# A change to a kernel

A Trainium2 kernel in raw Bass. Each change is traced through the code before it is run; then its result is given, and at the end why.

## The inputs

From the reference program:

~~~python
kernel_name = 'mk_decoder_postln_d1_seqx_r8_5a9664'
~~~

The reference program's inputs, by name, type and shape:

~~~text
x: float32 [64, 64, 128]
ctx_1024: float32 [64, 64, 128]
L0_attn_mask: bool [4, 256]
L0_attn_W_qk: float32 [128, 1024]
L0_attn_W_v: float32 [128, 128]
L0_attn_W_out: float32 [128, 128]
L0_attn_b_out: float32 [128]
L0_attn_conv: float32 [8, 21]
L0_xattn_w_igate: float32 [4, 384]
L0_xattn_b_igate: float32 [4]
L0_xattn_w_fgate: float32 [4, 384]
L0_xattn_b_fgate: float32 [4]
L0_xattn_ln_weight: float32 [128]
L0_ffn_shared_up: float32 [1, 128, 512]
L0_ffn_shared_down: float32 [1, 512, 128]
L0_ffn_routed_up: float32 [8, 128, 512]
L0_ffn_routed_down: float32 [8, 512, 128]
L0_ffn_router_w: float32 [128, 8]
~~~

## The kernel

This version passes the check below. Parts that the changes do not touch are left out, as marked.

~~~python
import concourse.bass as bass
from concourse import mybir
from contextlib import ExitStack
F32 = mybir.dt.float32
F32R = mybir.dt.float32r
BF16 = mybir.dt.bfloat16
I32 = mybir.dt.int32
ALU = mybir.AluOpType
ACT = mybir.ActivationFunctionType
AX = mybir.AxisListType
P = 128
B, S, D = 64, 64, 128
NT = B * S // P
GT = 4
NG = NT // GT
W = GT * P
H, DQ = 8, 64
DV = D // H
MAXPOS = 10
NH, DH = 4, 32
FF, E = 512, 8
# ... lines 22 to 31 left out
ROW = D + 2
GATE, DEST = D, D + 1
# ... lines 34 to 52 left out
def spread(ap, shape):
    return ap.unsqueeze(len(shape) - 1).broadcast_to(shape)
def decoder_layer(nc, x, ctx_in, w_qk, w_v, w_out, b_out, conv, w_ig, b_ig, w_fg, b_fg, ln_w,
                  sh_up, sh_down, ro_up, ro_down, router_w, out):
    es = ExitStack()
    def sb(name, shape, dt=F32):
        return es.enter_context(nc.sbuf_tensor(name, shape, dt))
# ... lines 60 to 65 left out
    ctx_tok = ctx_in.rearrange("(t a) s d -> (a s) t d", a=2)
    out_tok = out.rearrange("(t a) s d -> (a s) t d", a=2)
    conv_pad = nc.dram_tensor("conv_pad", (H, P), F32, kind="Internal").ap()
    slots = nc.dram_tensor("slots", (E * REG + FILL_TILES * P, ROW), F32, kind="Internal").ap()
    routed = nc.dram_tensor("routed", (2 * B * S + DUMP * P, D), F32, kind="Internal").ap()
    tkr = sb("tkr", [P, NT, ROW])
    tok = tkr[:, :, 0:D]
    x2T = sb("x2T", [P, NT * P])
    total_in = sb("total_in", [P, NT, D])
    wup = sb("wup", [P, E * FF])
    wdn = sb("wdn", [P, E * FC * D])
    sup = sb("sup", [P, FF])
    sdn = sb("sdn", [P, FC, D])
    ident = sb("ident", [P, P])
# ... lines 80 to 82 left out
    bout = sb("bout", [P, D])
    wv = sb("wv", [P, D])
    wo = sb("wo", [P, D])
    wq_hi = sb("wq_hi", [P, H, D], F32R)
    wq_lo = sb("wq_lo", [P, H, D], F32R)
    xT_hi = [sb(f"xT_hi{n}", [P, W], F32R) for n in range(2)]
    xT_lo = [sb(f"xT_lo{n}", [P, W], F32R) for n in range(2)]
    cpad = sb("cpad", [H, P])
    cin = sb("cin", [H, 2 * MAXPOS + 1])
    bias = sb("bias", [P, H, S])
    gw = sb("gw", [2 * NH, 3 * D])
# ... lines 94 to 98 left out
    lnw = sb("lnw", [P, D])
# ... lines 100 to 110 left out
    probT = sb("probT", [P, GT * P])
    vblk = sb("vblk", [P, GT * 8, 2, DV + 1])
    rden = sb("rden", [P, GT, H])
    o = sb("o", [P, D])
    oT = sb("oT", [P, P])
    res = sb("res", [P, GT, D])
    stats = sb("stats", [P, GT, 6])
# ... lines 118 to 124 stand in the diff
    cT = [sb(f"cT{n}", [P, W]) for n in range(2)]
    qblk = [sb(f"qblk{n}", [P, 2 * GT, NH, S]) for n in range(2)]
    vals = [sb(f"vals{n}", [P, GT, NH, DH + 1]) for n in range(2)]
    fpre = sb("fpre", [P, P])
    flog = sb("flog", [P, P])
    logf = sb("logf", [P, P])
    cumf = sb("cumf", [P, P])
# ... lines 132 to 149 left out
    hst = [sb(f"hst{n}", [P, GT * NH, DH]) for n in range(2)]
    nsq = sb("nsq", [P, GT * NH])
    hsq = sb("hsq", [P, GT * NH, DH])
    hlw = sb("hlw", [P, GT * NH, DH])
# ... lines 154 to 196 left out
    yr = [rh[0][:, :, :, :].rearrange("p a h s -> p (a h s)")[:, n * D:(n + 1) * D] for n in range(4)]
    xrT = cT[0][:, 0:2 * P].rearrange("p (a d) -> p a d", a=2)
    wst = [a[:, :, :].rearrange("p a b -> p (a b)") for a in (decay, cmat)]
    wst_hi, wst_lo = ([w[:, 4 * q:4 * q + 4, :].rearrange("p a b -> p (a b)") for q in range(2)] for w in (wq_hi, wq_lo))
    xp_hi, xp_lo = ([w[1][:, q * 2 * P:(q + 1) * 2 * P] for q in range(2)] for w in (xT_hi, xT_lo))
    x2_hi, x2_lo = ([w[:, 4 * n:4 * n + 4, :].rearrange("p a b -> p (a b)") for n in range(2)] for w in (wq_hi, wq_lo))
    sup_hi, sup_lo = xT_hi[0], xT_lo[0]
# ... lines 204 to 219 stand in the diff
    ld_y = [sem(f"ld_y{n}") for n in range(NG)]
    scat = [sem(f"scat{n}") for n in range(NR)]
    def g4(t):
        return bass.ds(t, GT)
    SH_BANK = [0, 1, 7, 3]
    FIN_BANK = [4, 5, 0, 1, 2, 3, 6, 7]
    A_TILES = [(3, g + 1) for g in range(NG - 3)] + [(4, NG - 2), (0, NG - 2), (4, NG - 1)]
    D_TILES = [(1, g + 1) for g in range(NG - 3)] + [(0, NG - 3), (4, NG - 2), (0, NG - 2)]
    def total(t):
        g, k = t // GT, t % GT
        return bank[FIN_BANK[g]][:, k * D:(k + 1) * D]
    def x_bank(g):
# ... lines 232 to 237 stand in the diff
    @block.sync
    def _(sp):
        def load_x(g):
            r = slice(g * GT, g * GT + GT)
            if g > 1:
                sp.wait_ge(s["ld_tok"], 16 * (g - 1))
            sp.dma_start(tok[:, r, :], x_tok[:, r, :]).then_inc(s["ld_tok1" if g == 1 else "ld_tok"], 16)
        sp.dma_start(cin[:, :], conv).then_inc(s["ld_conv"], 16)
        load_x(0)
        sp.dma_start(wqk, w_qk).then_inc(s["ld_wqk"], 16)
        load_x(1)
        sp.dma_start(gw[0:NH, :], w_ig).then_inc(s["ld_gw"], 16)
        sp.dma_start(gw[NH:2 * NH, :], w_fg).then_inc(s["ld_gw"], 16)
        for dst, src in ((bi[:, :], bass.AP(tensor=b_ig.tensor, offset=0, ap=[[0, P // NH], [1, NH], [1, 1]])),
                         (bf[:, :], bass.AP(tensor=b_fg.tensor, offset=0, ap=[[0, P // NH], [1, NH], [1, 1]])),
                         (rw[:, :], router_w),
# ... lines 254 to 261 stand in the diff
        sp.wait_ge(s["pre_ok"], 1)
        for n in range(FILL_TILES // DUMP):
            rows = slice(E * REG + n * DUMP * P, E * REG + (n + 1) * DUMP * P)
            if n > 0:
                sp.wait_ge(s["pr_ps"], 2 * n)
            sp.dma_start(slots[rows, :].rearrange("(b p) r -> p b r", p=P), prefill[:, :, :]).then_inc(s["st_out"], 16)
        sp.dma_start(sup[:, :], sh_up[0]).then_inc(s["ld_sh"], 16)
        sp.dma_start(sdn[:, :, :], sh_down[0].rearrange("(c p) h -> p c h", p=P)).then_inc(s["ld_sh"], 16)
        sp.dma_start(wdn[:, :].rearrange("p (e c h) -> p e c h", e=E, c=FC),
# ... lines 271 to 278 stand in the diff
            if g > 0:
                sp.wait_ge(s["tk_ok"], 16 * g)
            sp.dma_start(tk1[:, r, 0:D], tok[:, r, :]).then_inc(s["tk_ok"], 16)
        for g in range(5):
            context(g)
        sp.wait_ge(s["iota_ok"], 1)
        sp.dma_start(wup[:, :].rearrange("p (e f) -> p e f", e=E), ro_up.rearrange("e h f -> h e f")).then_inc(s["ld_wup"], 16)
        for g in range(NG):
# ... lines 287 to 312 left out
        for e in range(E):
            row = sp.value_load(padi[0:1, e:e + 1], min_val=0, max_val=E * REG - P)
            sp.dma_start(slots[bass.ds(row, P), :], slots[E * REG + e * P:E * REG + e * P + P, :]).then_inc(s["st_pad"], 16)
        sp.wait_ge(s["toff_ok"], 2)
        sp.wait_ge(scat[NR - 2], 16 * 2 * RT)
        pair_loop(PAIRS[0] // NP, PAIRS[1] // NP)
        sp.wait_ge(s["toff_ok"], 3)
        sp.wait_ge(scat[NR - 1], 16 * 2 * RT)
# ... lines 321 to 327 stand in the diff
            sp.wait_ge(sc_y[n], 16 * len(range(n, SLOT_TILES, 4)))
        for g in range(NG):
            r = slice(g * GT, g * GT + GT)
            if g >= 2:
                sp.wait_ge(ld_y[max(g - 3, 0)], 32)
            for k, y in enumerate((y0, y1)):
                sp.dma_start(y[:, r, :], routed[k * B * S:(k + 1) * B * S, :].rearrange("(p t) d -> p t d", t=NT)[:, r, :])\
                    .then_inc(ld_y[g], 16)
        for g in range(NG):
            r = slice(g * GT, g * GT + GT)
            sp.wait_ge(s["fina_ok"], A_TILES[g][1])
            sp.wait_ge(s["find_ok"], D_TILES[g][1])
            sp.dma_start(out_tok[:, r, :], fin[:, r, :]).then_inc(s["st_fin"], 16)
        sp.wait_ge(s["st_fin"], 16 * NG)
    @block.gpsimd
    def _(pool):
        st = Steps(pool, s["const_p"])
        def x_lo(g, q):
# ... lines 346 to 349 left out
            pool.tensor_tensor(xT_lo[q][:, :], xTp[q][:, :], xT_hi[q][:, :], ALU.subtract).then_inc(s["xlo_ok"], 1)
        def bias_in(g):
            r = g4(g * GT) if not isinstance(g, int) else slice(g * GT, g * GT + GT)
            pool.wait_ge(s["ld_attn"], 16 * 3)
            pool.wait_ge(s["xT_ps"], g + 1)
            pool.tensor_tensor(tok[:, r, :], tok[:, r, :], bout[:, :].unsqueeze(1).broadcast_to([P, GT, D]), ALU.add)\
                .then_inc(s["tokb_ok"], 1)
        st(pool.memset(ident[:, :], 0.0))
        st(pool.affine_select(out=ident[:, :], in_=ident[:, :], compare_op=ALU.not_equal, fill=1.0,
# ... lines 359 to 365 left out
        st(pool.memset(cen[:, :], -1.0 / DH))
        for h in range(NH):
            v = cen[:, h * DH:(h + 1) * DH]
            st(pool.affine_select(out=v, in_=v, compare_op=ALU.is_ge, fill=0.0, base=-h * DH, pattern=[[0, DH]], channel_multiplier=1))
            st(pool.affine_select(out=v, in_=v, compare_op=ALU.is_ge, fill=0.0, base=(h + 1) * DH - 1, pattern=[[0, DH]], channel_multiplier=-1))
        st(pool.tensor_tensor(cen[:, :], cen[:, :], ident[:, :], ALU.add))
# ... lines 372 to 384 left out
        for q in range(2):
            pool.memset(qblk[q][:, :, :, :], 0.0).then_inc(s["qzero_ok"], 1)
# ... lines 387 to 390 left out
        mst = Steps(pool, s["mask_ok"])
        key = ident[:, :].rearrange("p (i r) -> p i r", i=GT)[:, :, HR // 2:HR]
        tiles = [P, 2 * GT, GT, HR // 2]
        for q in range(2):
            mst(pool.tensor_copy(al[q][:, :, :, :].rearrange("p k a (i r) -> p (k a) i r", i=GT),
                                 key.unsqueeze(1).broadcast_to(tiles)))
        for a in range(2):
            mst(pool.tensor_scalar(drop_s[:, a, :].rearrange("p (i r) -> p i r", i=GT), key, BIG, None, ALU.mult))
        mst(pool.tensor_scalar(drop_s[:, :, 0], drop_s[:, :, 0], -BIG, None, ALU.add))
        pool.wait_ge(s["gw_ok"], 1)
        mst(pool.tensor_scalar(emul[:, :], onlymask[:, :], -1.0, None, ALU.add))
        mst(pool.tensor_scalar(row[:, NH:2 * NH], row[:, NH:2 * NH], onlymask[:, 0:1], None, ALU.add))
        for q in range(2):
            for k in range(GT):
                r = slice(k * HR, k * HR + 2 * NH)
                mst(pool.tensor_scalar(al[q][r, k, :, :], al[q][r, k, :, :], a_add[r, 0:1], None, ALU.add))
        pool.wait_ge(s["ld_small"], 16 * 4)
        mst(pool.tensor_scalar(onlymask[:, :], onlymask[:, :], -2.0 * BIG, None, ALU.mult))
        mst(pool.tensor_tensor(bi[:, :], bi[:, :], onlymask[:, :], ALU.add))
        def weighted(g):
            pool.wait_ge(s["h_ok"], 2 * g + 2)
            if g > 0:
                pool.wait_ge(s["res1_ok"], g)
# ... lines 414 to 419 stand in the diff
            if n % (2 * GT) == 0:
                pool.wait_ge(s["slot_ok"], g // 2 + 1)
                pool.wait_ge(s["tk_ok"], 16 * (g + 1))
            pool.indirect_dma_start(slots, bass.IndirectOffsetOnAxis(ap=slot[:, k, t:t + 1], axis=0),
# ... lines 424 to 430 stand in the diff
            pool.wait_ge(s["u_ps"], GT * 5 + 1)
            scatter(2)
            pool.wait_ge(s["dd_ps"], GT * 5 + 4)
            scatter(3)
            pool.wait_ge(s["u_ps"], GT * 5 + 2)
            scatter(4)
            pool.wait_ge(s["lg_ps"], 4)
            scatter(5)
            pool.wait_ge(s["u_ps"], GT * 5 + 4)
            scatter(6)
        def in_seventh():
            g, first = 6, 7
# ... lines 443 to 449 stand in the diff
            pool.wait_ge(s["dd_ps"], GT * g + 4)
            scatter(first + 3)
            pool.wait_ge(s["lg_ps"], g - 1)
            scatter(first + 4)
            pool.wait_ge(s["u_ps"], GT * g + 4)
            scatter(first + 5)
        def in_last():
            g, first = NG - 1, 13
            pool.wait_ge(s["dd_ps"], GT * g + 1)
            scatter(first)
            weighted(g - 1)
            pool.wait_ge(s["dd_ps"], GT * g + 2)
            scatter(first + 1)
            pool.wait_ge(s["dd_ps"], GT * g + 3)
            scatter(first + 2)
            pool.wait_ge(s["u_ps"], GT * g + 1)
            scatter(first + 3)
            pool.wait_ge(s["dd_ps"], GT * g + 4)
            scatter(first + 4)
            pool.wait_ge(s["u_ps"], GT * g + 2)
# ... lines 470 to 472 left out
            pool.wait_ge(s["u_ps"], GT * g + 4)
# ... lines 474 to 482 left out
            pool.wait_ge(s["shd_ps"], g)
            scatter(first + 3)
        pool.wait_ge(s["s_ps"], NT)
        pool.iota(tk1[:, :, :].bitcast(I32)[:, :, DEST], [[1, NT]], base=B * S, channel_multiplier=NT).then_inc(s["iota_ok"], 1)
        pool.wait_ge(s["iota_ok"], 1)
        pool.wait_ge(s["igsteps"], 4)
        pool.wait_ge(s["mask_ok"], N_MASK)
# ... lines 490 to 497 stand in the diff
        weighted(NG - 1)
        first = IN_B
        pool.wait_ge(s["shu_ps"], FC + 2)
        scatter(first)
        pool.wait_ge(s["x2T_ps"], NG - 1)
        scatter(first + 1)
        pool.wait_ge(s["shu_ps"], FC + FC)
# ... lines 505 to 531 left out
    def _(act):
# ... lines 533 to 565 left out
        def turned_x(g):
            act.wait_ge(s["x1T_ps"], g + 1)
            act.activation(xTp[g % 2][:, :], x_bank(g)[:, :], ACT.Copy).then_inc(s["x1T_ok"], 1)
        def turned_ctx(g):
            act.wait_ge(s["cT_ps"], g + 1)
            act.activation(cT[g % 2][:, :], c_bank(g)[:, :], ACT.Copy).then_inc(s["cT_ok"], 1)
        def queries(g, h):
            r = slice(h * DH, (h + 1) * DH)
# ... lines 574 to 580 stand in the diff
            act.wait_ge(s["g_ps"], g + 1)
            act.activation(flog[:, :], bank[7][:, 0:P], ACT.Abs, bias=bf[:, 0:1]).then_inc(s["fabs_ok"], 1)
            act.activation(fpre[:, :], bank[7][:, 0:P], ACT.Identity, bias=bf[:, 0:1])
            act.wait_ge(s["fabs_ok"], g + 1)
            act.activation(flog[:, :], flog[:, :], ACT.Exp, scale=-1.0).then_inc(s["fexp_ok"], 1)
            act.wait_ge(s["fexp_ok"], g + 1)
            act.activation(flog[:, :], flog[:, :], ACT.Ln, bias=1.0).then_inc(s["flog_ok"], 1)
        def maxima(g):
# ... lines 589 to 594 left out
        def group_a(g, q, more, turn=True, first=False, front=False):
# ... lines 596 to 619 left out
            if front:
                act.wait_ge(s["qzero_ok"], 2)
# ... lines 622 to 630 left out
            if front:
                values(0)
# ... lines 633 to 641 left out
        act.dma_start(wv[:, :], w_v).then_inc(s["ld_attn"], 16)
        act.dma_start(wo[:, :], w_out).then_inc(s["ld_attn"], 16)
        act.dma_start(bout[:, :], bass.AP(tensor=b_out.tensor, offset=0, ap=[[0, P], [1, D]])).then_inc(s["ld_attn"], 16)
        act.wait_ge(s["xT_ps"], 1)
        act.activation(xT_hi[0][:, :], bank[7][:, :], ACT.Copy).then_inc(s["xhi_ok"], 1)
        act.wait_ge(s["ld_wqk"], 16)
# ... lines 648 to 683 left out
        def decays(g, k):
            act.wait_ge(s["dd_ps"], GT * g + k + 1)
            act.activation(decay[:, k % 2, :], bank[3 + k % 2][:, 256:512], ACT.Exp).then_inc(s["decay_ok"], 1)
        def heads_of(j):
            return bank[5 + j][:, 0:264].rearrange("p (n d) -> p n d", d=DH + 1)[:, :, 0:DH]
        def heads_keep(g):
# ... lines 690 to 692 left out
            for j in range(2):
                act.activation(hst[g % 2][:, 8 * j:8 * j + 8, :], heads_of(j), ACT.Copy).then_inc(s["h_ok"], 1)
        def squares(g):
            for j in range(2):
                act.activation(hsq[:, 8 * j:8 * j + 8, :], heads_of(j), ACT.Square).then_inc(s["hsq_ok"], 1)
            act.activation(nsq[:, :], nrm[:, :, :].rearrange("p k h -> p (k h)"), ACT.Square, scale=LN_EPS ** 0.5,
                           bias=neps[:, 0:1]).then_inc(s["nsq_ok"], 1)
        def rsqrt_h(g):
            act.wait_ge(s["hva_ok"], g + 1)
            act.activation(hln[:, :], hva[:, :], ACT.Ln).then_inc(s["hln_ok"], 1)
            act.wait_ge(s["hln_ok"], g + 1)
            act.activation(hrs[:, :], hln[:, :], ACT.Exp, scale=-0.5).then_inc(s["hrs_ok"], 1)
        def rsqrt_x(g):
            rsqrt(s["mv1_ok"], GT * g + GT, mv[:, :, 1], lnv[:, :], s["lnv1_ok"], rstd[:, :], s["rstd1_ok"], g + 1)
        def group_b(g):
            now, before, last = 0 <= g < NG, 0 <= g - 1 < NG, 0 <= g - 2 < NG
            after, second = 0 <= g + 1 < NG, 0 <= g + 2 < NG
# ... lines 710 to 717 left out
            if before:
                squares(g - 1)
            if last:
                rsqrt_x(g - 2)
            if now:
                decays(g, 1)
            if after:
# ... lines 725 to 731 stand in the diff
                decays(g, 2)
            if g == NG - 1:
                shared_gelu(0, [0, 1])
                act.preload_act_table_set("natural_log_exp_and_others")
            if after:
                queries(g + 1, 2)
                queries(g + 1, 3)
# ... lines 739 to 742 left out
            if after:
# ... lines 744 to 762 left out
        act.wait_ge(s["st_out"], 16 * (FILL_TILES // DUMP))
        turned_x(1)
        group_b(0)
        act.wait_ge(s["ld_sh"], 32)
# ... lines 767 to 814 left out
        act.wait_ge(s["ld_wup"], 16)
# ... lines 816 to 828 left out
        def last_rstd(g):
            r = slice(g * GT, g * GT + GT)
            act.wait_ge(s["mv2_ok"], GT * g + GT)
            act.activation(lnf[:, r], mvf[:, r, 1], ACT.Ln, bias=eps[:, 0:1]).then_inc(s["lnv2_ok"], 1)
            act.wait_ge(s["lnv2_ok"], g + 1)
            act.activation(rstdf[:, r], lnf[:, r], ACT.Exp, scale=-0.5).then_inc(s["rstd2_ok"], 1)
        def last_act(g):
# ... lines 836 to 838 left out
            m.then_inc(s["fina_ok"], 1)
# ... lines 840 to 846 left out
    def _(pe):
        mm = pe.matmul
        def warm(n):
            for _ in range(n):
                mm(bank[4][:, 0:P], ident[:, :], ident[:, :], start=True, stop=True)
        def filler(b, n):
            for _ in range(n):
                mm(bank[b][:, 0:P], ident[:, :], ident[:, :], start=True, stop=True)
        def x_turn(g):
            if g == 0:
                pe.wait_ge(s["ld_tok"], 16)
            if g == 1:
                pe.wait_ge(s["ld_tok1"], 16)
                pe.wait_ge(s["xT_ok"], 1)
            if g >= 2:
                pe.wait_ge(s["ld_tok"], 16 * g)
                pe.wait_ge(s["v_ok"], 2 * (g - 1))
            for k in range(GT):
                m = pe.transpose(bank[7][:, k * P:(k + 1) * P], tok[:, g * GT + k, :], ident[:, :])
# ... lines 866 to 875 left out
        def proj(g, k):
            pe.wait_ge(s["oT_ok"], GT * g + k + 1)
            mm(bank[2 + k % 2][:, 264:264 + D], oT[:, :], wo[:, :], start=True, stop=True).then_inc(s["pr_ps"], 1)
        def out_turn(g, k):
            pe.wait_ge(s["o_ok"], GT * g + k + 1)
            pe.transpose(bank[2 + k % 2][:, 136:136 + P], o[:, :], ident[:, :]).then_inc(s["oT_ps"], 1)
# ... lines 882 to 894 left out
        def values(g):
            pe.wait_ge(s["xT_ok"], min(g + 2, NG))
            for k in range(GT):
                for a in range(2):
                    for half in range(2):
                        m = mm(bank[7][half * S:(half + 1) * S, k * P + a * 64:k * P + a * 64 + 64],
                               xTp[g % 2][:, k * P + a * S:k * P + a * S + S],
                               wv[:, :].rearrange("p (j e d) -> p e j d", e=2, d=DV)[:, half],
                               start=True, stop=True)
            m.then_inc(s["v_ps"], 1)
        def prob_turn(g, k):
            pe.wait_ge(s["exp_ok"], GT * g + k + 1)
            pe.wait_ge(s["pT_ok"], GT * g + k + 1)
            for j in range(4):
                m = pe.transpose(bank[6][:, j * P:(j + 1) * P], prob[:, k, j * P:(j + 1) * P], ident[:, :])
# ... lines 910 to 921 left out
        def group_a(g):
            more, first, last = g + 1 < NG, g == 0, g == NG - 1
            scores(g, 0)
            if not first:
                values(g)
# ... lines 927 to 941 left out
            if first:
                pe.wait_ge(s["ld_attn"], 16 * 3)
                values(0)
# ... lines 945 to 971 left out
            prob_turn(g, 2)
            out_turn(g, 1)
            if more:
                z_mm(g + 1, 6)
                z_mm(g + 1, 7)
            if last:
                pe.wait_ge(s["qblk_ok"], NH)
                filler(4, 4)
# ... lines 980 to 990 stand in the diff
                pe.wait_ge(s["qblk_ok"], NH * g)
            pe.wait_ge(s["x1_ok"], GT * g + GT)
            for k in range(GT):
                m = pe.transpose(x_bank(g)[:, k * P:(k + 1) * P], tok[:, g * GT + k, :], ident[:, :])
            m.then_inc(s["x1T_ps"], 1)
        def centred(g):
            for k in range(GT):
                m = mm(c_bank(g)[:, k * P:(k + 1) * P], cT[g % 2][:, k * P:(k + 1) * P], cen[:, :], start=True, stop=True)
            m.then_inc(s["vc_ps"], 1)
        def gates(g):
            pe.wait_ge(s["x1T_ok"], g + 1)
            pe.wait_ge(s["cT_ok"], g + 1)
# ... lines 1003 to 1014 left out
        pe.wait_ge(s["ld_gw"], 32)
        for c in range(3):
            m = pe.transpose(bank[6][:, 8 * c:8 * c + 8], gw[:, c * D:(c + 1) * D], ident[0:8, 0:8])
        m.then_inc(s["gwT_ps"], 1)
        for h in range(H):
# ... lines 1020 to 1024 left out
            if h == 5:
                pe.wait_ge(s["const_p"], 4)
                pe.wait_ge(s["ld_hank"], 16)
                mm(bank[2][:, :], flip[:, :], hankel.rearrange("p h s -> p (h s)"), start=True, stop=True).then_inc(s["hank_ps"], 1)
        pe.wait_ge(s["const_v"], 1)
        pe.wait_ge(s["bias_ok"], 1)
# ... lines 1031 to 1044 left out
        def floors(g):
            pause(pe, s["emx_ok"], g + 1, s["passed_pe"])
            pe.transpose(bank[7][:, 2 * P:3 * P], emx[:, :], ident[:, :]).then_inc(s["fl_ps"], 1)
        def qk(g, k):
            q, t = g % 2, GT * g + k
            if t >= 2:
                pe.wait_ge(s["c_ok"], t - 1)
            if k == 0:
                pe.wait_ge(s["qblk_ok"], NH * g + NH)
                pe.wait_ge(s["al_ok"], g + 1)
                pe.wait_ge(s["rh_ok"], NH * (g + 1))
            bk = bank[3 + k % 2]
            for a in range(2):
                mm(bk[a * S:(a + 1) * S, 0:256], cT[q][:, k * P + a * S:k * P + a * S + S],
                   qblk[q][:, 2 * k + a, :, :], start=True, stop=True)
            for a in range(2):
                m = mm(bk[a * S:(a + 1) * S, 256:512], al[q][:, k, a, :], rh[q][:, a, :, :], start=True, stop=True)
# ... lines 1062 to 1069 stand in the diff
                pe.wait_ge(s["slot_ok"], (g - 3) // 2)
                pe.wait_ge(s["cum_ok"], (g - 3) // 2)
            pause(pe, s["c_ok"], GT * g + k + 1, s["passed_pe"])
            for h in range(NH):
                for a in range(2):
                    r = slice(a * S, (a + 1) * S)
                    c = (k % 2) * 132 + h * 33
                    m = mm(bank[5 + k // 2][r, c:c + 33], cmat[r, k % 2, h * S:(h + 1) * S],
                           vals[q][r, k, h, :], start=True, stop=True)
            m.then_inc(s["u_ps"], 1)
        def x2_turn(g):
# ... lines 1081 to 1083 left out
            for k in range(GT):
                m = pe.transpose(bank[2][:, k * P:(k + 1) * P], tok[:, g * GT + k, :], ident[:, :])
# ... lines 1086 to 1091 left out
        def ranks(r):
            pe.wait_ge(s["hotb_ok"], r + 1)
            if r >= NR - 2:
                pe.wait_ge(s["hsq_ok"], 2 * NG)
# ... lines 1096 to 1115 left out
                mm(u, sup_lo[:, f], x2_hi[g % 2], start=False, stop=False)
                mm(u, sup_hi[:, f], x2_lo[g % 2], start=False, stop=True).then_inc(s["shu_ps"], 1)
        def group_b(g):
            now, last = 0 <= g < NG, 0 <= g - 2 < NG
            after, second = 0 <= g + 1 < NG, 0 <= g + 2 < NG
            if now:
                floors(g)
                qk(g, 0)
# ... lines 1124 to 1133 stand in the diff
            if now:
                qk(g, 2)
                av(g, 0)
            if last:
                x2_turn(g - 2)
            if now:
                qk(g, 3)
# ... lines 1141 to 1149 left out
            if g == NG - 2:
                pe.wait_ge(s["ld_sh"], 32)
# ... lines 1152 to 1154 left out
            if g == NG - 1:
                pe.wait_ge(s["c_ok"], NT - 1)
# ... lines 1157 to 1166 left out
        def sh_down_mm(g):
# ... lines 1168 to 1170 left out
            for k in range(GT):
                for c in range(FC):
                    m = mm(bank[4 + g % 2][:, k * D:(k + 1) * D], shT[g % 2][:, c, k * P:(k + 1) * P], sdn[:, c, :],
                           start=(c == 0), stop=(c == FC - 1))
                m.then_inc(s["shk_ps"] if k < GT - 1 else s["shd_ps"], 1)
        pe.wait_ge(s["c_ok"], NT)
# ... lines 1177 to 1183 left out
        pe.wait_ge(s["hsq_ok"], 2 * NG)
# ... lines 1185 to 1200 left out
        def turn(t):
# ... lines 1202 to 1204 left out
            pe.transpose(bank[t % 2][:, 0:P], xr[t % NX][:, 0:D], ident[:, :]).then_inc(s["xr_ps"], 1)
# ... lines 1206 to 1214 left out
        def down(t, n):
# ... lines 1216 to 1219 left out
            for c in range(FC):
                m = mm(bank[6 + n % 2][:, 0:D], hT[:, n % 2, c * P:(c + 1) * P],
                       wdn[:, bass.ds(e * (FC * D) + c * D, D)], start=(c == 0), stop=(c == FC - 1))
            m.then_inc(s["y_ps"], 1)
        def turn_pair(p, m, i):
            pe.wait_ge(ld_xr[m], 16 * (i + 1))
            for a in range(2):
                if a == 0 and not (isinstance(p, int) and p < 2):
                    pe.wait_ge(s["xrT_ok"], 2 * p - 2)
                pe.transpose(bank[m % 2][:, a * P:(a + 1) * P], xr[2 * m + a][:, 0:D], ident[:, :]).then_inc(s["xr_ps"], 1)
# ... lines 1230 to 1242 left out
        def down_pair(p, q):
            e = expert(p)
            pe.wait_ge(s["hT_ok"], 2 * p + 2)
            for a in range(2):
                if not (isinstance(p, int) and p == 0):
                    pe.wait_ge(s["y_ok"], 2 * p + a - 1)
                for c in range(FC):
                    m = mm(bank[6 + a][:, 0:D], hTp[:, q, c // 2, c % 2, a, :],
                           wdn[:, bass.ds(e * (FC * D) + c * D, D)], start=(c == 0), stop=(c == FC - 1))
# ... lines 1252 to 1259 left out
        def base_in(g):
# ... lines 1261 to 1268 left out
            mm(bank[FIN_BANK[g]][:, :], ident[:, :], total_in[:, g * GT:g * GT + GT, :], start=True, stop=False, skip_group_check=True)
        def sums(g):
            r = slice(g * GT, g * GT + GT)
            pe.wait_ge(ld_y[g], 32)
            mm(bank[FIN_BANK[g]][:, :], ident[:, :], y0[:, r, :], start=False, stop=False, skip_group_check=True)
            mm(bank[FIN_BANK[g]][:, :], ident[:, :], y1[:, r, :], start=False, stop=True, skip_group_check=True).then_inc(s["tot_ps"], 1)
# ... lines 1275 to 1279 left out
        pe.wait_ge(s["ld_wdn"], 16)
# ... lines 1281 to 1307 left out
    def _(dve):
# ... lines 1309 to 1312 left out
        dve.wait_ge(s["ld_conv"], 16)
        lo = S - 1 - MAXPOS
        nn = 2 * MAXPOS + 1
        dve.tensor_copy(cpad[:, lo:lo + nn], cin[:, :]).then_inc(s["cpad_ok"], 1)
        dve.tensor_copy(cpad[:, 0:lo], cin[:, 0:1].broadcast_to([H, lo])).then_inc(s["cpad_ok"], 1)
        dve.tensor_copy(cpad[:, lo + nn:P], cin[:, nn - 1:nn].broadcast_to([H, P - lo - nn])).then_inc(s["cpad_ok"], 1)
# ... lines 1319 to 1325 left out
        tt(xT_lo[0][:, :], bank[7][:, :], xT_hi[0][:, :], ALU.subtract).then_inc(s["xlo_ok"], 1)
        for w in range(2):
            for e in range(2):
                dve.wait_ge(s["wq_ok"], 2 * w + e + 1)
                stt(wq_cut[1][:, w, :, e, :], wqk_cut[:, w, :, e, :], DQ ** -0.5 if w == 0 else 1.0, wq_cut[0][:, w, :, e, :],
                    ALU.mult, ALU.subtract).then_inc(s["wqlo_ok"], 1)
        for q in range(2):
            st(dve.memset(vals[q][:, :, :, DH:DH + 1], 1.0))
# ... lines 1334 to 1338 left out
        dve.wait_ge(s["ld_small"], 16 * 4)
        st(tsc(lnw[:, :], lnw[:, :], 1.0, None, ALU.add))
        dve.wait_ge(s["gwT_ps"], 1)
        st(dve.tensor_copy(gwT[:, :, :], bank[6][:, 0:24].rearrange("p (a b) -> p a b", a=3)))
        st(tt(gwT[:, 1, :], gwT[:, 1, :], gwT[:, 2, :], ALU.add))
# ... lines 1344 to 1348 left out
        st(dve.tensor_reduce(row[:, :], ident[:, :].rearrange("p (k r) -> p r k", k=GT)[:, 0:2 * NH, :], AX.X, ALU.add))
        st(dve.tensor_reduce(a_add[:, :], row[:, NH:2 * NH], AX.X, ALU.add))
        st(tsc(a_add[:, :], a_add[:, :], -1.0, None, ALU.mult))
        st(dve.tensor_reduce(onlymask[:, :], ident[:, :].rearrange("p (i r) -> p i r", i=GT)[:, :, HR // 2:HR], AX.XY, ALU.add))
        dve.sem_inc(s["gw_ok"], 1)
        dve.wait_ge(s["hank_ps"], 1)
        dve.tensor_copy(bias[:, :, :].rearrange("p h s -> p (h s)"), bank[2][:, :]).then_inc(s["bias_ok"], 1)
        dve.wait_ge(s["bias_ok"], 1)
        def layernorm(g, mv_sem, rstd_sem, src, dst, done):
            dve.wait_ge(rstd_sem, g + 1)
            for k in range(GT):
                tsc(dst[:, k, :], src[:, k, :], mv[:, k, 0:1], rstd[:, k:k + 1],
                    ALU.subtract, ALU.mult).then_inc(done, 1)
        def scores(g, k, st):
            dve.wait_ge(s["s_ps"], GT * g + k + 1)
            p3 = prob[:, k, :].rearrange("p (h j) -> p h j", h=H)
            tt(prob[:, k, :].rearrange("p (e x) -> p e x", e=2), pair[:, :, 0:256],
               bias[:, :, :].rearrange("p (e c) j -> p e (c j)", e=2), ALU.add).then_inc(s["read_ok"], 1)
            dve.wait_ge(s["read_ok"], GT * g + k + 1)
            st(dve.tensor_reduce(negmax[:, k, :], p3, AX.X, ALU.max))
            tt(p3, p3, spread(negmax[:, k, :], [P, H, S]), ALU.subtract).then_inc(s["logit_ok"], 1)
        def head_out(g, k, st):
# ... lines 1371 to 1373 left out
            tt(o[:, :].rearrange("p (h d) -> p h d", h=H), u[:, :, 0:DV],
               spread(rden[:, k, :], [P, H, DV]), ALU.mult).then_inc(s["o_ok"], 1)
        def residual(g, k):
# ... lines 1377 to 1379 left out
            tt(res[:, k, :], bank[2 + k % 2][:, 264:264 + D], tok[:, g * GT + k, :], ALU.add).then_inc(s["res_ok"], 1)
            dve.wait_ge(s["res_ok"], GT * g + k + 1 + GT)
            dve.bn_stats(stats[:, k, :], res[:, k, :]).then_inc(s["stat_ok"], 1)
            pause(dve, s["stat_ok"], GT * g + k + 1, s["passed_dve"])
# ... lines 1384 to 1391 left out
        def front_rows(g):
# ... lines 1393 to 1396 left out
            ist(stt(logf[:, :], fpre[:, :], 0.0, flog[:, :], ALU.min, ALU.subtract))
            ist(dve.tensor_tensor_scan(cumf[:, :], keep_s[:, :, :].rearrange("p a s -> p (a s)"), logf[:, :], 0.0,
                                       ALU.mult, ALU.add))
            ist(stt(arow[:, :], bank[7][:, P:2 * P], bi[:, 0:1], cumf[:, :], ALU.add, ALU.subtract))
        def front_max(g):
            if g > 0:
                dve.wait_ge(s["rh_ok"], NH * g)
            ist(dve.tensor_tensor_scan(amax[:, :], drop_s[:, :, :].rearrange("p a s -> p (a s)"), arow[:, :], 0.0,
                                       ALU.add, ALU.max))
            tt(mrow[:, :], cumf[:, :], amax[:, :], ALU.add).then_inc(s["mrow_ok"], 1)
# ... lines 1407 to 1448 left out
        def score(g, k):
            t = GT * g + k
            dve.wait_ge(s["decay_ok"], t + 1)
            if t >= 2:
                dve.wait_ge(s["u_ps"], t - 1)
            stt(cmat[:, k % 2, :], bank[3 + k % 2][:, 0:256], DH ** -0.5, decay[:, k % 2, :],
                ALU.mult, ALU.mult).then_inc(s["c_ok"], 1)
        def normaliser(g):
            dve.wait_ge(s["u_ps"], GT * g + GT)
            dve.wait_ge(s["floor_ok"], g + 1)
            for j in range(2):
                u = bank[5 + j][:, 0:264].rearrange("p (n d) -> p n d", d=DH + 1)
                m = dve.tensor_reduce(nrm[:, 2 * j:2 * j + 2, :].rearrange("p k h -> p (k h)"), u[:, :, DH:DH + 1], AX.X, ALU.max,
# ... lines 1462 to 1465 left out
        def logits_out(g):
            if g >= 2 and g % 2 == 0:
                dve.wait_ge(s["hotb_ok"], g // 2)
            pause(dve, s["lg_ps"], g + 1, s["passed_dve"])
            dve.tensor_copy(lg[:, (g % 2) * GT:(g % 2) * GT + GT, :], bank[2][:, 0:GT * E].rearrange("p (k e) -> p k e", k=GT)).then_inc(s["lg_ok"], 1)
        def variance(g):
            dve.wait_ge(s["hsq_ok"], 2 * g + 2)
            bst(dve.tensor_reduce(hva[:, :], hsq[:, :, :], AX.X, ALU.add))
            dve.wait_ge(s["nsq_ok"], g + 1)
            stt(hva[:, :], hva[:, :], 1.0 / DH, nsq[:, :], ALU.mult, ALU.add).then_inc(s["hva_ok"], 1)
        def residual_b(g):
            dve.wait_ge(s["hrs_ok"], g + 1)
            dve.wait_ge(s["hlw_ok"], g + 1)
            tt(hlw[:, :, :], hlw[:, :, :], spread(hrs[:, :], [P, GT * NH, DH]), ALU.mult).then_inc(s["hn_ok"], 1)
            dve.wait_ge(s["hn_ok"], g + 1)
            h3 = hlw[:, :, :].rearrange("p (k h) d -> p k (h d)", k=GT)
            tt(res[:, :, :], h3, tok[:, g4(g * GT), :], ALU.add).then_inc(s["res1_ok"], 1)
            dve.wait_ge(s["res1_ok"], g + 1)
        def moments_b(g):
# ... lines 1485 to 1487 left out
            pause(dve, s["lnd_ok"], g + 1, s["passed_dve"])
            for k in range(GT):
                dve.bn_aggr(mv[:, k, :], stats[:, k, :]).then_inc(s["mv1_ok"], 1)
        def x2_out(g):
            layernorm(g, s["mv1_ok"], s["rstd1_ok"], res, tok[:, g * GT:g * GT + GT, :], s["x2_ok"])
# ... lines 1493 to 1495 left out
        def route_logits(b):
            dve.wait_ge(s["lg_ok"], 2 * b + 2)
            r(dve.tensor_reduce(m8[:, :], lg[:, :, :], AX.X, ALU.max))
            tt(lg[:, :, :], lg[:, :, :], spread(m8[:, :], full), ALU.subtract).then_inc(s["lmax_ok"], 1)
        def route_choice(b):
# ... lines 1501 to 1504 left out
            r(stt(cand[:, :, :], lg[:, :, :], 1.0, first_expert, ALU.is_equal, ALU.mult))
            r(dve.tensor_reduce(m8[:, :], cand[:, :, :], AX.X, ALU.max))
            r(tt(hot[:, 0, :, :], cand[:, :, :], spread(m8[:, :], full), ALU.is_equal))
            r(dve.tensor_reduce(psum_e[:, :], lg[:, :, :], AX.X, ALU.add))
        def route_second(b):
            r(stt(lg[:, :, :], hot[:, 0, :, :], -2.0, lg[:, :, :], ALU.mult, ALU.add))
            r(dve.tensor_reduce(p2nd[:, :], lg[:, :, :], AX.X, ALU.max))
            r(tt(cand[:, :, :], lg[:, :, :], spread(p2nd[:, :], full), ALU.is_equal))
            r(tt(cand[:, :, :], cand[:, :, :], first_expert, ALU.mult))
            r(dve.tensor_reduce(m8[:, :], cand[:, :, :], AX.X, ALU.max))
        def route_hot(b):
            r(tt(hot[:, 1, :, :], cand[:, :, :], spread(m8[:, :], full), ALU.is_equal))
            tt(hotb[:, :, :], hot[:, 0, :, :], hot[:, 1, :, :], ALU.add).then_inc(s["hotb_ok"], 1)
        def route_gates(b):
            c = slice(b * RT, b * RT + RT)
            r(dve.reciprocal(tkr[:, c, GATE], psum_e[:, :]))
            r(tt(tk1[:, c, GATE], p2nd[:, :], tkr[:, c, GATE], ALU.mult))
        def route_slots(b):
# ... lines 1523 to 1525 left out
            r(tt(sel[:, :, :, :], at[:, 0:RT * E].rearrange("p (t e) -> p t e", e=E).unsqueeze(1).broadcast_to([P, 2, RT, E]),
                 hot[:, :, :, :], ALU.mult))
            dve.tensor_reduce(slot[:, :, b * RT:b * RT + RT], sel[:, :, :, :], AX.X, ALU.max).then_inc(s["slot_ok"], 1)
        def tiles_of(rows, edge):
            r(tt(cnt[:, :], rows, io_reg[:, :], ALU.subtract))
            n = edge.shape[-1]
            r(tt(gt[:, :, 0:n], spread(cnt[:, :], [1, E, n]), edge[:, :].unsqueeze(1).broadcast_to([1, E, n]), ALU.is_gt))
            r(dve.tensor_reduce(ntile[:, :], gt[:, :, 0:n], AX.X, ALU.add))
        def table(lo, n, tau, unit):
            tiles, to = [1, n, E], slice(lo, lo + n)
            r(tt(tcmp[:, 0:n, :], ctile[:, :].unsqueeze(1).broadcast_to(tiles), spread(io_tau[:, 0:n], tiles), ALU.is_le))
            r(dve.tensor_reduce(texp[:, 0:n], tcmp[:, 0:n, :], AX.X, ALU.add))
            r(tsc(texp[:, 0:n], texp[:, 0:n], float(E - 1), None, ALU.min))
            r(dve.tensor_copy(texpi[:, to], texp[:, 0:n]))
            r(tt(tcmp[:, 0:n, :], tcmp[:, 0:n, :], skip[:, :].unsqueeze(1).broadcast_to(tiles), ALU.mult))
            r(dve.tensor_reduce(toff[:, 0:n], tcmp[:, 0:n, :], AX.X, ALU.add))
            r(stt(toff[:, 0:n], tau[:, 0:n], float(unit), toff[:, 0:n], ALU.mult, ALU.add))
            dve.tensor_copy(toffi[:, to], toff[:, 0:n]).then_inc(s["toff_ok"], 1)
        def spend(n, first=False):
            r(tsc(capf[:, 1:E + 1], ctile[:, :], float(n), None, ALU.min))
            if first:
                r(tt(used[:, 0:E], capf[:, 1:E + 1], capf[:, 0:E], ALU.subtract))
            else:
                r(tt(gt[:, :, 0], capf[:, 1:E + 1], capf[:, 0:E], ALU.subtract))
                r(tt(used[:, 0:E], used[:, 0:E], gt[:, :, 0], ALU.add))
        def first_table():
            dve.wait_ge(s["cum_ok"], NR // 2)
            tiles_of(cum[:, NR // 2, :], io_full)
            r(dve.tensor_tensor_scan(ctile[:, :], one8[:, :], ntile[:, :], 0.0, ALU.mult, ALU.add))
            r(tsc(skip[:, :], ntile[:, :], -2.0 * P, float(REG), ALU.mult, ALU.add))
# ... lines 1556 to 1559 left out
        def next_table(n, rows, edge, lo, count, unit):
            tiles_of(rows, edge)
            r(tt(more[:, :], used[:, 1:E + 1], used[:, 0:E], ALU.subtract))
            r(tsc(tau0[:, :], io_tau[:, :], used[:, 0:1], None, ALU.add))
            r(tt(ntile[:, :], ntile[:, :], used[:, 0:E], ALU.subtract))
            r(dve.tensor_tensor_scan(ctile[:, :], one8[:, :], ntile[:, :], 0.0, ALU.mult, ALU.add))
            r(tt(ntile[:, :], more[:, :], ntile[:, :], ALU.subtract))
            r(tsc(skip[:, :], ntile[:, :], float(unit), float(REG), ALU.mult, ALU.add))
# ... lines 1568 to 1573 left out
        def third_table():
            dve.wait_ge(s["cum_ok"], NR)
            dve.tensor_copy(padi[:, :], cum[:, NR, :]).then_inc(s["cnt_ok"], 1)
            next_table(2, cum[:, NR, :], io_full, PAIRS[1], MATES - PAIRS[1], 2 * P)
            spend(MATES - PAIRS[1])
            r(tsc(used[:, 0:E], used[:, 0:E], 2.0, None, ALU.mult))
        def alone_table():
            next_table(3, cum[:, NR, :], io_128, MATES, ALONE, P)
        def base(g):
            dve.wait_ge(s["shd_ps"], g + 1)
# ... lines 1584 to 1589 stand in the diff
            if now:
                score(g, 0)
            if placed:
                route_choice((g - 4) // 2)
            if before and not placed:
# ... lines 1595 to 1600 stand in the diff
                variance(g - 1)
                route_second((g - 4) // 2)
            if after and not placed:
                front_rows(g + 1)
            if now:
                score(g, 2)
            if placed:
                route_hot((g - 4) // 2)
                front_rows(g + 1)
            if after:
# ... lines 1611 to 1615 left out
            if after:
# ... lines 1617 to 1645 left out
        def x2_low(g):
# ... lines 1647 to 1649 left out
            tt(x2_lo[g % 2], x2T[:, g * W:(g + 1) * W], x2_hi[g % 2], ALU.subtract).then_inc(s["xlo_ok"], 1)
        dve.wait_ge(s["const_p"], N_TABLES)
        for g in range(NG):
            group_b(g)
            if g == 2:
                dve.wait_ge(s["xhi_ok"], NG + 1)
                tt(sup_lo[:, :], sup[:, :], sup_hi[:, :], ALU.subtract).then_inc(s["xlo_ok"], 1)
# ... lines 1657 to 1687 left out
        def w_out(t, n):
            e = dve.value_load(texpi[0:1, bass.ds(t - MATES, 1)], min_val=0, max_val=E - 1)
            if t >= 2 * MATES + 2:
                pause(dve, s["up_ps"], t - 1, s["passed_dve"])
            dve.tensor_copy(wst[n % 2], wup[:, bass.ds(e * FF, FF)]).then_inc(s["wst_ok"], 1)
        def y_out(t, n, times):
# ... lines 1694 to 1696 left out
            tsc(yr[n % 4][:, :], bank[6 + n % 2][:, 0:D], xr[n % NX][:, GATE:GATE + 1], None,
                ALU.mult).then_inc(s["y_ok"], 1)
        def w_low(p, q):
            e = dve.value_load(texpi[0:1, bass.ds(p, 1)], min_val=0, max_val=E - 1)
            pause(dve, s["wq_ok"], 5 + p, s["passed_dve"])
            tt(wst_lo[q], wup[:, bass.ds(e * FF, FF)], wst_hi[q], ALU.subtract).then_inc(s["wst_ok"], 2)
        def rows_low(p, q):
            dve.wait_ge(s["xhi_ok"], 2 * NG + 2 + p)
            tt(xp_lo[q], bank[q][:, 0:2 * P], xp_hi[q], ALU.subtract).then_inc(s["xrT_ok"], 2)
# ... lines 1706 to 1717 left out
        dve.wait_ge(s["ld_wup"], 16)
# ... lines 1719 to 1742 left out
        def statistics(g):
            dve.wait_ge(s["tot_ps"], g + 1)
            if g >= 1:
                dve.wait_ge(s["mv2_ok"], GT * g)
# ... lines 1747 to 1749 left out
            pause(dve, s["stat_ok"], NT + g + 1, s["passed_dve"])
            for k in range(GT):
                dve.bn_aggr(mvf[:, g * GT + k, :], stats[:, k, :]).then_inc(s["mv2_ok"], 1)
        def shifts(g):
            r = slice(g * GT, g * GT + GT)
            dve.wait_ge(s["rstd2_ok"], g + 1)
            stt(shift[:, r], mvf[:, r, 0], -1.0, rstdf[:, r], ALU.mult, ALU.mult).then_inc(s["shift_ok"], 1)
        def fourth(g, lo, hi):
            if g != NG - 2:
                dve.wait_ge(s["fina_ok"], A_TILES[g][1])
            for t in range(g * GT + lo, g * GT + hi):
                m = tsc(fin[:, t, :], total(t), mvf[:, t, 0:1], rstdf[:, t:t + 1], ALU.subtract, ALU.mult)
            if hi == GT:
                m.then_inc(s["find_ok"], 1)
# ... lines 1764 to 1770 left out
        dve.wait_ge(s["rstd2_ok"], NG - 1)
# ... lines 1772 to 1793 left out
~~~

## The check

Each version is built for the chip and then run in the instruction-level simulator with its race detector on. The run must end, and the outputs must be finite and agree with the reference within bounds. A version can fail by a data race, a semaphore race, a deadlock, NaN or inf, wrong values, a read of memory that it has not written, or a refusal by the build. The simulator fills memory that was never written with NaN and refuses most reads of bytes that still belong to an earlier tile.

## Change 1, to the kernel above

~~~diff
--- before.py
+++ after.py
@@ -118,7 +118,9 @@
     mv = sb("mv", [P, GT, 2])
     lnv = sb("lnv", [P, GT])
     rstd = sb("rstd", [P, GT])
-    cs = sb("cs", [P, GT, D])
+    cs = [sb(f"cs{n}", [P, GT, D]) for n in range(2)]
+    vsum = sb("vsum", [P, GT * NH])
+    vavg = sb("vavg", [P, GT * NH])
     x1T = sb("x1T", [P, W])
     hankel = probT[0:S, :].rearrange("p (h s) -> p h s", h=H)
     xTp = [xT, x1T]
@@ -204,16 +206,16 @@
     hT = prob[:, 2:4, :]
     hTp = prob[:, :, :].rearrange("p (q b) (c a d) -> p q b c a d", q=2, c=2, a=2)
     y0, y1, fin = (a[:, :].rearrange("p (t d) -> p t d", d=D) for a in (wup, wdn, x2T))
-    names = """ld_tok ld_tok1 ld_wqk ld_conv ld_hank hank_ps bias_ok qzero_ok ld_attn ld_small ld_gw ld_wup ld_wdn ld_sh st_cpad cpad_ok
+    names = """ld_tok ld_tok1 ld_wqk ld_conv ld_hank hank_ps bias_ok qzero_ok ld_attn ld_small ld_gw ld_wup ld_wdn ld_sh cpad_ok
     const_p const_v wq_ok read_ok gwT_ps gw_ok vsteps xT_ps xT_ok xhi_ok xlo_ok
     wqlo_ok z_ps z_ok s_ps v_ps v_ok logit_ok exp_ok pT_ps pT_ok av_ps o_ok oT_ps oT_ok pr_ps
     res_ok stat_ok mv_ok lnv_ok rstd_ok x1_ok asteps cs_ok x1T_ps x1T_ok cT_ps cT_ok g_ps
     vc_ps nrm_ok nsq_ok fabs_ok fexp_ok flog_ok igsteps al_ok rh_ok mrow_ok emx_ok floor_ok qblk_ok
-    vals_ok dd_ps decay_ok c_ok u_ps h_ok hsq_ok hva_ok hn_ok hln_ok hrs_ok res1_ok mv1_ok lnv1_ok
+    vals_ok vsum_ok valp_ok dd_ps decay_ok c_ok u_ps h_ok hsq_ok hva_ok hn_ok hln_ok hrs_ok res1_ok mv1_ok lnv1_ok
     rstd1_ok x2_ok bsteps x2T_ps lg_ps lg_ok lmax_ok lexp_ok tokb_ok lnd_ok fl_ps hlw_ok
     tk_ok x2e_ok shift_ok rsteps hotb_ok rank_ps cum_ok slot_ok cnt_ok toff_ok st_pad iota_ok
     pre_ok mask_ok shu_ps sh_ok shd_ps shk_ps base_ok xr_ps xrT_ok up_ps wst_ok hT_ok y_ps y_ok passed_pool
-    passed_dve passed_act passed_pe mv2_ok lnv2_ok rstd2_ok fina_ok find_ok tot_ps st_fin st_out""".split()
+    passed_dve passed_pe mv2_ok lnv2_ok rstd2_ok fina_ok find_ok tot_ps st_fin st_out""".split()
     s = {n: sem(n) for n in names}
     ld_xr = [sem(f"ld_xr{n}") for n in range(NP)]
     sc_y = [sem(f"sc_y{n}") for n in range(4)]
@@ -232,6 +234,8 @@
         return bank[4 if g == 0 else 0]
     def places(r):
         return bank[5 if r < NR - 2 else 6][:, 264:264 + (RT + 1) * E]
+    BY_PE = [0, 5, 6, 7]
+    BY_POOL = [1, 2, 3, 4]
     def c_bank(g):
         return bank[5 if g == 0 else 1]
     block = es.enter_context(nc.Block())
@@ -254,8 +258,8 @@
                          (lnw[:, :], bass.AP(tensor=ln_w.tensor, offset=0, ap=[[0, P], [1, D]]))):
             sp.dma_start(dst, src).then_inc(s["ld_small"], 16)
         sp.wait_ge(s["cpad_ok"], 3)
-        sp.dma_start(conv_pad, cpad[:, :]).then_inc(s["st_cpad"], 16)
-        sp.wait_ge(s["st_cpad"], 16)
+        sp.dma_start(conv_pad, cpad[:, :]).then_inc(s["st_pad"], 16)
+        sp.wait_ge(s["st_pad"], 16)
         sp.dma_start(hankel, bass.AP(tensor=conv_pad.tensor, offset=0, ap=[[1, S], [P, H], [1, S]])).then_inc(s["ld_hank"], 16)
         for g in range(2, NG):
             load_x(g)
@@ -271,8 +275,12 @@
                      ro_down.rearrange("e (c p) h -> p e c h", p=P)).then_inc(s["ld_wdn"], 16)
         def context(g):
             if g > 0:
-                sp.wait_ge(s["cT_ps"], g)
-            sp.dma_start(cs[:, :, :], ctx_tok[:, g * GT:g * GT + GT, :]).then_inc(s["cs_ok"], 16)
+                sp.wait_ge(s["cs_ok"], 16 * g)
+            if g > 1:
+                sp.wait_ge(s["cT_ps"], g - 1)
+            if g - 2 in BY_POOL:
+                sp.wait_ge(s["valp_ok"], BY_POOL.index(g - 2) + 1)
+            sp.dma_start(cs[g % 2][:, :, :], ctx_tok[:, g * GT:g * GT + GT, :]).then_inc(s["cs_ok"], 16)
         def second_copy(g):
             r = slice(g * GT, g * GT + GT)
             sp.wait_ge(s["x2_ok"], GT * g + GT)
@@ -321,7 +329,7 @@
         pair_loop(PAIRS[1] // NP, MATES // NP)
         pair_again(MATES // NP, 0)
         sp.wait_ge(s["toff_ok"], 4)
-        sp.wait_ge(s["st_pad"], 16 * E)
+        sp.wait_ge(s["st_pad"], 16 * (E + 1))
         for t in range(2 * MATES, SLOT_TILES):
             load_alone(t)
         for n in range(4):
@@ -414,6 +422,15 @@
             pool.tensor_tensor(hlw[:, :, :].rearrange("p (k h) d -> p k (h d)", k=GT),
                                hst[g % 2][:, :, :].rearrange("p (k h) d -> p k (h d)", k=GT),
                                lnw[:, :].unsqueeze(1).broadcast_to([P, GT, D]), ALU.mult).then_inc(s["hlw_ok"], 1)
+        def values_p(g):
+            if g > 1:
+                pool.wait_ge(s["u_ps"], GT * (g - 1))
+            pool.wait_ge(s["cs_ok"], 16 * (g + 1))
+            pool.wait_ge(s["vsum_ok"], BY_POOL.index(g) + 1)
+            c3 = cs[g % 2][:, :, :].rearrange("p k (h d) -> p (k h) d", h=NH)
+            mst(pool.tensor_scalar(vavg[:, :], vsum[:, :], 1.0 / DH, None, ALU.mult))
+            pool.tensor_tensor(vals[g % 2][:, :, :, :].rearrange("p k h d -> p (k h) d")[:, :, 0:DH], c3,
+                               spread(vavg[:, :], [P, GT * NH, DH]), ALU.subtract).then_inc(s["valp_ok"], 1)
         def scatter(n):
             t, k = n // 2, n % 2
             g = t // GT
@@ -424,7 +441,7 @@
                                     (tkr, tk1)[k][:, t, :], None).then_inc(scat[g // 2], 16)
         def in_sixth():
             weighted(4)
-            pool.wait_ge(s["vc_ps"], 7)
+            pool.wait_ge(s["vc_ps"], 3)
             scatter(0)
             pool.wait_ge(s["dd_ps"], GT * 5 + 3)
             scatter(1)
@@ -443,7 +460,7 @@
             weighted(g - 1)
             pool.wait_ge(s["dd_ps"], GT * g + 2)
             scatter(first)
-            pool.wait_ge(s["vc_ps"], g + 2)
+            pool.wait_ge(s["vc_ps"], 4)
             scatter(first + 1)
             pool.wait_ge(s["u_ps"], GT * g + 1)
             scatter(first + 2)
@@ -490,8 +507,11 @@
         for h in range(NH // 2, NH):
             pool.tensor_scalar(rh[0][:, :, h, :], amax[:, :].rearrange("p (a s) -> p a s", a=2),
                                row[:, NH + h:NH + h + 1], row[:, h:h + 1], ALU.mult, ALU.add).then_inc(s["rh_ok"], 1)
+        values_p(1)
         for g in range(1, 5):
             weighted(g - 1)
+            if g + 1 in BY_POOL:
+                values_p(g + 1)
         in_sixth()
         in_seventh()
         in_last()
@@ -574,7 +594,7 @@
             act.activation(qblk[g % 2][r, :, h, :], x_bank(g)[r, :].rearrange("p (n s) -> p n s", s=S),
                            ACT.Copy).then_inc(s["qblk_ok"], 1)
         def values(g):
-            act.wait_ge(s["vc_ps"], g + 1)
+            act.wait_ge(s["vc_ps"], BY_PE.index(g) + 1)
             act.activation(vals[g % 2][:, :, :, 0:DH], c_bank(g)[:, :].rearrange("p (k h d) -> p k h d", k=GT, h=NH),
                            ACT.Copy).then_inc(s["vals_ok"], 1)
         def gates(g):
@@ -725,7 +745,8 @@
                 queries(g + 1, 0)
                 queries(g + 1, 1)
                 gates(g + 1)
-                values(g + 1)
+                if g + 1 in BY_PE:
+                    values(g + 1)
             if before:
                 rsqrt_h(g - 1)
             if now:
@@ -980,11 +1001,13 @@
             proj(g, 1)
             heads(g, 2)
         def turn_ctx(g):
-            if g > 0:
-                pe.wait_ge(s["vals_ok"], g)
+            if g - 1 in BY_PE:
+                pe.wait_ge(s["vals_ok"], BY_PE.index(g - 1) + 1)
+            elif g > 0:
+                pe.wait_ge(s["cT_ok"], g)
             pe.wait_ge(s["cs_ok"], 16 * (g + 1))
             for k in range(GT):
-                m = pe.transpose(c_bank(g)[:, k * P:(k + 1) * P], cs[:, k, :], ident[:, :])
+                m = pe.transpose(c_bank(g)[:, k * P:(k + 1) * P], cs[g % 2][:, k, :], ident[:, :])
             m.then_inc(s["cT_ps"], 1)
         def turn_x(g):
             if g > 0:
@@ -1062,8 +1085,10 @@
             m.then_inc(s["dd_ps"], 1)
         def av(g, k):
             q = g % 2
-            if k == 0:
-                pe.wait_ge(s["vals_ok"], g + 1)
+            if k == 0 and g in BY_PE:
+                pe.wait_ge(s["vals_ok"], BY_PE.index(g) + 1)
+            if k == 0 and g in BY_POOL:
+                pe.wait_ge(s["valp_ok"], BY_POOL.index(g) + 1)
             if g > 0 and k % 2 == 0:
                 pe.wait_ge(s["hsq_ok"], 2 * g - 1 + k // 2)
             if k == 0 and g >= 5 and g % 2 == 1:
@@ -1124,10 +1149,10 @@
                 qk(g, 1)
             if after:
                 gates(g + 1)
-            if after:
+            if g + 1 in BY_PE:
                 centred(g + 1)
             if g == NG - 1:
-                pe.wait_ge(s["vals_ok"], NG)
+                pe.wait_ge(s["vals_ok"], len(BY_PE))
                 sh_up_mm(0, [1])
                 pe.wait_ge(s["floor_ok"], NG)
                 sh_up_mm(0, [2])
@@ -1584,6 +1609,13 @@
             r = slice(g * GT, g * GT + GT)
             stt(total_in[:, r, :], tok[:, r, :], 2.0, bank[4 + g % 2][:, :].rearrange("p (k d) -> p k d", k=GT),
                 ALU.mult, ALU.add).then_inc(s["base_ok"], 1)
+        def head_sums(g):
+            n = BY_POOL.index(g)
+            dve.wait_ge(s["cs_ok"], 16 * (g + 1))
+            if n > 0:
+                dve.wait_ge(s["valp_ok"], n)
+            dve.tensor_reduce(vsum[:, :], cs[g % 2][:, :, :].rearrange("p k (h d) -> p (k h) d", h=NH), AX.X, ALU.add)\
+                .then_inc(s["vsum_ok"], 1)
         def group_b(g):
             now, before, last, after = 0 <= g < NG, 0 <= g - 1 < NG, 0 <= g - 2 < NG, 0 <= g + 1 < NG
             placed, chosen = g >= 4 and g % 2 == 0, g >= 3 and g % 2 == 1
@@ -1595,6 +1627,8 @@
                 variance(g - 1)
             if last:
                 x2_out(g - 2)
+            if g + 1 in BY_POOL:
+                head_sums(g + 1)
             if now:
                 score(g, 1)
             if placed:
~~~

### Trace

1. The hunks, in order.
- Buffers: `cs` becomes two tiles `[P, GT, D]`; `vsum` and `vavg` `[P, 16]` are new.
- Names: `st_cpad` and `passed_act` go; `vsum_ok` and `valp_ok` come.
- `BY_PE = [0,5,6,7]` and `BY_POOL = [1,2,3,4]` are added.
- SP: the conv_pad store counts on `st_pad`, whose final wait becomes `16 * (E + 1)`. `context` alternates between `cs[0]` and `cs[1]` with new waits.
- Pool: `values_p` is new, called for 1, then for 2, 3, 4 after `weighted(0..2)`. The two scatter waits on `vc_ps` become 3 and 4.
- ACT: `values` only for BY_PE, waiting on its index.
- PE: `turn_ctx`, `av`, `centred` and the last-group wait are re-counted.
- DVE: `head_sums` is new, in `group_b` before `score(g, 1)`.

2. Names and space. Two semaphores leave and two arrive, so the count is unchanged. No printed line still uses `st_cpad` or `passed_act`; left-out ACT lines cannot be read. Growth is 2048 + 64 + 64 = 2176 bytes per partition; the whole sum cannot be formed from the printed lines.

3. `st_pad`. The first store brings 16 and SP waits for 16 before loading `hankel`. The E pad stores are issued later on SP, giving 16 + 16*8 = 144, which is `16 * (E + 1)`. No pad store can be in flight at the first wait, so no other increment can meet it.

4. `cs` loads. `context(0)` writes `cs[0]` with no wait; `context(1)` waits `cs_ok` 16. `context(2)` waits `cs_ok` 32 and `cT_ps` 1. `context(3)` waits 48, `cT_ps` 2, `valp_ok` 1. `context(4)`: 64, 3, `valp_ok` 2. `context(6)`: 96, 5, `valp_ok` 4. `context(7)`: 112 and `cT_ps` 6, since group 5 is not in BY_POOL. The skill's DMA page warns that two DMAs in flight on one semaphore can meet each other's waits. Here `sp.wait_ge(s["cs_ok"], 16 * g)` keeps only one in flight.

5. Does a load overwrite `cs` under a reader? The readers of group g are the PE transposes (`cT_ps` g+1), the DVE reduce and the Pool subtract. Pool waits `vsum_ok`, so `valp_ok` covers the reduce too. For `context(3)`, `cT_ps` 2 and `valp_ok` 1 cover all three readers of `cs[1]`.

6. `vsum` and `vavg`. `head_sums(2)` has n = 1 and waits `valp_ok` 1, after the Pool has read `vsum`. `vavg` is written under `mst`, then read by the subtract. The definition of `Steps` is left out, but dependent pairs such as the `onlymask` multiply followed by the `bi` add use it in this way. The next write of `vavg` waits `vsum_ok` n+1, which follows `valp_ok` n. Extra increments of `mask_ok` come after Pool has passed `N_MASK`, and a greater-or-equal wait is not harmed.

7. Operands and values. The reduce takes `[P, 16, 32]` over X into `[P, 16]`, fp32 in SBUF on DVE. The Pool subtract has `[P, 16, 32]` on every operand (`spread` gives the last dimension), all SBUF, so the ban on Pool touching PSUM is not met. The old path was cT transposed against `cen` = identity minus 1/32 inside each head, that is context minus its head mean. `vsum * 1.0 / DH` subtracted from `c3` is the same quantity, and `(k h)` matches the layout of `vals`. The ones column DH is not written.

8. `vals` reuse. `values_p(2)` waits `u_ps` 4, all of `av(0, *)`; `values_p(4)` waits 12, through `av(2, *)`. `values(5)` on ACT overwrites `vals[1]`, last read by `av(3, *)`. It waits `vc_ps` 2 from `centred(5)`, issued in PE `group_b(4)`. The skill's TensorE page says matmuls start and complete in program order, so `av(3)` in the earlier group has finished. Pool's write of group 3 is before that through `valp_ok` 3 in `av(3, 0)`.

9. Counts on PE and ACT. `vc_ps` runs 1, 2, 3, 4 for groups 0, 5, 6, 7; `vals_ok` likewise. `av(5, 0)` waits 2, `av(7, 0)` waits 4, and `len(BY_PE)` is 4. Scatter waits 7 and 8 meant groups 6 and 7, which are now 3 and 4.

10. Could `turn_ctx` hit bank 1 while ACT reads it? For groups 2 to 5 the previous group is in BY_POOL and only `turned_ctx` reads its bank, so `cT_ok` >= g closes that collision. `turn_ctx(6)` waits `vals_ok` 2, after `values(5)` read the bank. `turn_ctx(1)` waits `vals_ok` 1 and uses another bank than group 0. `centred(5)` follows `gates(5)`, which waits `cT_ok` 6.

11. Did the old `vals_ok` wait order anything else for PE? Banks 5 and 6 are held by `hsq_ok` and by `c_ok`, the latter after DVE has run `normaliser`, if it stands in the left-out end of a group. `qblk` is held by `qblk_ok`. The readers of what PE's `gates` writes in bank 7 feed `flog_ok`, then DVE, then `emx_ok`. No printed access depended on the removed wait alone.

12. Is there a cycle? DVE `group_b(0)` gives `vsum_ok` 1 from `cs_ok` 32. Pool `values_p(1)` then gives `valp_ok` 1, opening `context(3)`, `head_sums(2)` and `av(1)`. Pool's `weighted(0)` needs `h_ok` 2 and `values_p(2)` needs `u_ps` 4, both from group 0, plus `cs_ok` 48, which needs `cs_ok` 32 and `cT_ps` 1. `head_sums(3)` in `group_b(2)` needs `cs_ok` 64 and `valp_ok` 2, both from earlier work.

13. Middle and end of the chain. `values_p(3)` needs `h_ok` 4, `res1_ok` 1, `u_ps` 8 and `vsum_ok` 3, all from groups 0 to 2. It stands before `weighted(2)`, which feeds `residual_b(2)`, and `vsum_ok` 3 was given in `group_b(2)`, so DVE does not wait on itself. `values_p(4)` needs `vsum_ok` 4 from `group_b(3)` and `u_ps` 12; `av(4)` comes later. SP at `context(4)` waits on `valp_ok` 2 and holds back `wup`, first needed after these groups. The calls of `context(5..7)` are left out; their `cT_ps` and `valp_ok` waits are on work two groups back.

14. Weighing. The riskiest new access is the DMA into `cs[g % 2]` while Pool and DVE still read it; `sp.wait_ge(s["valp_ok"], BY_POOL.index(g - 2) + 1)` closes it. Next is bank 1 in `turn_ctx`, closed by `pe.wait_ge(s["cT_ok"], g)`. What remains is space and left-out uses of changed names. The forecast is a pass.

Verdict before the run: it passes the check (chance of passing: 84 in 100).

### Result

The version passed the check. It also gave the right result on a Trainium2 chip.

## Why change 1 passed

A near version failed with a semaphore race:

~~~text
SemaphoreRace: PE (I-4864) waits for semaphore $148 cs_ok >= 16, which can be met by SP (I-97) (incremented it to 16) and also by SP (I-98) (incremented it to 32): on hardware the wait may pass after either.
~~~

From that version to this one:

~~~diff
--- before.py
+++ after.py
@@ -275,4 +275,6 @@
                      ro_down.rearrange("e (c p) h -> p e c h", p=P)).then_inc(s["ld_wdn"], 16)
         def context(g):
+            if g > 0:
+                sp.wait_ge(s["cs_ok"], 16 * g)
             if g > 1:
                 sp.wait_ge(s["cT_ps"], g - 1)
~~~

The riskiest place is the pair of context loads. With two `cs` tiles, the load of group 1 no longer needs the transposes of group 0 to be done, so the old wait on `cT_ps` could be dropped for g = 1. Both loads count on one semaphore, `cs_ok`, by 16.

In the near version nothing held `context(1)` behind `context(0)`. Its message says that PE's wait for `cs_ok >= 16` can be met by either of two SP instructions, I-97 or I-98; these are likely the loads of groups 0 and 1, and the waiter likely `turn_ctx(0)`.

The message says that the wait may pass after either, and the Trainium skill's DMA page gives the reason: with two DMAs in flight on one semaphore, early engine completions of the second can fill the count of the first. PE could then transpose a `cs[0]` that had only partly landed.

This version adds `sp.wait_ge(s["cs_ok"], 16 * g)`. SP issues load g only after 16*g has arrived, so each multiple of 16 has one source. The tile's reuse is held by `cT_ps` g-1 and, for groups 3 to 6, `valp_ok` 1 to 4.

The trace in hindsight. The forecast was right. Step 4 decided it: it found that `sp.wait_ge(s["cs_ok"], 16 * g)` "keeps only one in flight", which is what the near version lacked. Steps 2, 6, 11 and 13 rested partly on left-out lines: other uses of the removed names, the body of `Steps`, the place of `normaliser`, and the calls of `context(5..7)`. The pass settles these doubts for the check, and the chip run gave the right result.

To carry over. When a single buffer becomes two, its loads share one DMA semaphore and a wait asks for less than the total of the loads, check that each load is issued only after the earlier load's full count has arrived, apart from the waits that protect the buffer's readers.
